# A change to a kernel

A Trainium2 kernel in raw Bass. Each change is traced through the code before it is run; then its result is given, and at the end why.

## The inputs

From the reference program:

~~~python
kernel_name = 'mk_macaron_d1_jaxref_r8_663ae5'
_drawn_inputs = setup_inputs
def setup_inputs(seed: int=0):
    np.random.seed(seed)
    _w = jnp.asarray
    def _L0_attn_setup():
        import jax, jax.numpy as jnp
        import numpy as np
        import math
        DIM_EMB = 128
        DIM_QK = 128
        DIM_V = 128
        NORM_FACT = 1.0 / math.sqrt(DIM_EMB)
        key = jax.random.key(seed)
        k0, k1, k2, k3 = jax.random.split(key, 4)
        x = jax.random.normal(k0, (4, 512, DIM_EMB), dtype=jnp.float32)
        s = 1.0 / math.sqrt(DIM_EMB)
        Wq = jax.random.uniform(k1, (DIM_QK, DIM_EMB), jnp.float32, -s, s)
        Wk = jax.random.uniform(k2, (DIM_QK, DIM_EMB), jnp.float32, -s, s)
        Wv = jax.random.uniform(k3, (DIM_V, DIM_EMB), jnp.float32, -s, s)
        return {'x': x, 'Wq': Wq, 'Wk': Wk, 'Wv': Wv}
    _L0_attn_in = _L0_attn_setup()
    def _L0_ffn_setup():
        import jax, jax.numpy as jnp
        import numpy as np
        TOP_K = 8
        key = jax.random.key(seed)
        ks = jax.random.split(key, 6)
        B, S, D, F, E = (2, 128, 128, 64, 64)
        x = jax.random.normal(ks[0], (B, S, D), dtype=jnp.float32)
        centroids = jax.random.normal(ks[1], (E, D), dtype=jnp.float32) * 0.05
        expert_biases = jnp.zeros((E,), dtype=jnp.float32)
        Ws_up = jax.random.normal(ks[2], (D, F), dtype=jnp.float32) / np.sqrt(D)
        Ws_down = jax.random.normal(ks[3], (F, D), dtype=jnp.float32) / np.sqrt(F)
        W_up = jax.random.normal(ks[4], (E, D, F), dtype=jnp.float32) / np.sqrt(D)
        W_down = jax.random.normal(ks[5], (E, F, D), dtype=jnp.float32) / np.sqrt(F)
        return {'x': x, 'centroids': centroids, 'expert_biases': expert_biases, 'Ws_up': Ws_up, 'Ws_down': Ws_down, 'W_up': W_up, 'W_down': W_down}
    _L0_ffn_in = _L0_ffn_setup()
    _d = {'L0_attn_x': _L0_attn_in['x'], 'L0_attn_Wq': _L0_attn_in['Wq'], 'L0_attn_Wk': _L0_attn_in['Wk'], 'L0_attn_Wv': _L0_attn_in['Wv'], 'L0_ffn_centroids': _L0_ffn_in['centroids'], 'L0_ffn_expert_biases': _L0_ffn_in['expert_biases'], 'L0_ffn_Ws_up': _L0_ffn_in['Ws_up'], 'L0_ffn_Ws_down': _L0_ffn_in['Ws_down'], 'L0_ffn_W_up': _L0_ffn_in['W_up'], 'L0_ffn_W_down': _L0_ffn_in['W_down']}
    _x0 = _d['L0_attn_x']
    _d['L0_attn_x'] = jax.random.normal(jax.random.fold_in(jax.random.key(seed), 1), (1, 2048, 128), dtype=_x0.dtype)
    del _x0
    return _d
def setup_inputs(seed=0):
    import zlib
    import numpy as np
    out = dict(_drawn_inputs(seed))
    spreads = {'L0_ffn_expert_biases': (0.0, 0.1)}
    factors = {}
    for name, (base, spread) in spreads.items():
        noise = np.random.default_rng([zlib.crc32(name.encode()), seed]).standard_normal(out[name].shape)
        drawn = base * np.exp(spread * noise) if base else spread * noise
        out[name] = jnp.asarray(drawn.astype(out[name].dtype))
    for name, factor in factors.items():
        out[name] = (out[name] * factor).astype(out[name].dtype)
    return out
~~~

## The kernel

This version passes the check below. Parts that the changes do not touch are left out, as marked.

~~~python
import itertools
from contextlib import ExitStack
import concourse.bass as bass
from concourse import mybir
F32 = mybir.dt.float32
F32R = mybir.dt.float32r
ALU = mybir.AluOpType
ACT = mybir.ActivationFunctionType
AX = mybir.AxisListType.X
P = 128
CH = 512
TPC = CH // P
EPS = 1e-5
TOP = 8
LAG = 4
# ... lines 16 to 26 stand in the diff
TINY = 1e-15
def macaron_kernel(nc, x_d, wup_d, wdn_d, wsup_d, wsdn_d, cent_d, bias_d, wq_d, wk_d, wv_d, gates_d, out_d):
    T, D = x_d.shape
    E = cent_d.shape[1]
    F = wsup_d.shape[1]
    assert D == P and 2 * F == P and 2 * E == P and T % CH == 0
    NT = T // P
    NCH = T // CH
    PAIRS = E // 2
    UNITS = PAIRS + 1
    NQ = NT // GT
    GW = GT * P
# ... lines 39 to 42 left out
    PW = E * F // WP
    x_v = x_d.rearrange("(t p) d -> p t d", p=P)
    out_v = out_d.rearrange("(t p) d -> p t d", p=P)
    with ExitStack() as ctx:
        def sb(name, shape, dt=F32, stack=ctx):
            return stack.enter_context(nc.sbuf_tensor(name, shape, dt))
        def sem(name):
            return ctx.enter_context(nc.semaphore(name))
        x = sb("x", [P, NT, D])
        ident = sb("ident", [P, P])
        spread = sb("spread", [P, E], F32R)
        wup = [sb("wup_hi", [P, E * F], F32R), sb("wup_lo", [P, E * F], F32R)]
        wdn = [sb("wdn_hi", [P, PAIRS, D], F32R), sb("wdn_lo", [P, PAIRS, D], F32R)]
        early = ctx.enter_context(ExitStack())
        xnT_b = [sb("xnT_hi_b", [P, 2, CH], F32R, early)]
# ... lines 58 to 63 stand in the diff
        v = [sb("v_hi", [P, NT, D], F32R), sb("v_lo", [P, NT, D], F32R)]
        SM = E + F + 2 * D
        small = [sb("small_hi", [P, SM], F32R), sb("small_lo", [P, SM], F32R)]
# ... lines 67 to 72 stand in the diff
        LOADED = E + F + D
        cwT = sb("cwT", [P, CH], F32R)
        stat = sb("stat", [P, 2, TPC, 6])
        mv = sb("mv", [P, 2, TPC, 2])
        rs = sb("rs", [P, 2, 4, TPC])
        rec = sb("rec", [P, TPC, E])
        sil = sb("sil", [P, TPC, E])
        rest = sb("rest", [P, TPC, E])
        top = sb("top", [P, TPC, TOP])
        wsum = sb("wsum", [P, 2, TPC])
        cw2 = sb("cw2", [P, TPC, 2 * E])
        ffn = ctx.enter_context(ExitStack())
        sel = sb("sel", [P, EARLY, 2, F], F32R, ffn)
        gates = sb("gates", [E, CH], F32, ffn)
        wide = sb("wide", [P, NB, CH], F32, ffn)
        xnT_a = [sb("xnT_hi_a", [P, 2, CH], F32R, ffn), sb("xnT_lo_a", [P, 2, CH], F32R, ffn)]
        xn_a = sb("xn_a", [P, TPC, D], F32, ffn)
        biased_a, aff_a = sb("biased_a", [P, TPC, E], F32, ffn), sb("aff_a", [P, TPC, E], F32, ffn)
        gated = sb("gated", [P, NG, CH], F32, ffn)
        with ExitStack() as first:
            raw = sb("raw", [P, NR, PW], F32, first)
# ... lines 94 to 102 stand in the diff
        biased, aff = [biased_a, biased_b], [aff_a, aff_b]
        pT = [sb("pT_hi", [P, 2, NT, GW], F32R), sb("pT_lo", [P, 2, NT, GW], F32R)]
        prow = sb("prow", [P, T])
        pmax = sb("pmax", [P, KB])
# ... lines 107 to 109 left out
        oT = [sb("oT_hi", [P, GW], F32R), sb("oT_lo", [P, GW], F32R)]
        bank = [ctx.enter_context(nc.psum_tensor(f"bank{i}", [P, CH], F32)) for i in range(4)]
        lrow = ctx.enter_context(nc.psum_tensor("lrow", [P, 4 * CH], F32))
        hid = [lrow[:, i * CH:(i + 1) * CH] for i in range(NH)]
        gate = [bank[3][:, :], bank[1][:, :]]
        yacc = [bank[0], bank[1]]
# ... lines 116 to 122 stand in the diff
        s_id, s_spread = sem("ident_made"), sem("spread_made")
        s_wh, s_wl = sem("small_hi_made"), sem("small_lo_made")
        s_whi = sem("weight_piece_hi")
        s_w = sem("weight_piece_split")
        s_sel = sem("sel_piece_made")
        s_gates, s_gout = sem("gates_copied"), sem("gates_stored")
        s_wide = [sem(f"gates_spread{i}") for i in range(NB)]
        s_hid, s_gate = sem("hidden_ready"), sem("gate_ready")
        s_silu, s_gated = sem("silu_done"), sem("gated_done")
        s_ghi, s_glo, s_glop = sem("gated_hi_done"), sem("gated_lo_done_dve"), sem("gated_lo_done_pool")
        s_down = sem("down_done")
        s_dve = sem("dve_step")
        p_st, p_rs, p_xn, p_xT, p_hi, p_lo = (sem("p_" + n) for n in ("stats", "rstd", "xn", "xT", "hi", "lo"))
        p_aff, p_affs, p_bias, p_max, p_sil, p_top, p_w, p_inv, p_cw, p_cwT, p_cwr = (
            sem("p_" + n) for n in ("aff", "aff_read", "biased", "max", "sil", "top", "w", "inv", "cw", "cwT", "cwT_read"))
        e_y, e_yT, e_x, e_st, e_rs, e_xn, e_xT, e_hi, e_lo = (
            sem("e_" + n) for n in ("y", "yT", "x", "stats", "rstd", "xn", "xT", "hi", "lo"))
        e_pr, e_prhi, e_prlo = sem("e_proj"), sem("e_proj_hi"), sem("e_proj_lo")
        e_vhi, e_v = sem("e_value_hi"), sem("e_value_lo")
        w_T, w_hi, w_lo, w_A, w_Ahi, w_Alo = (sem("w_" + n) for n in ("turned", "turned_hi", "turned_lo", "qk", "qk_hi", "qk_lo"))
        a_l, a_mx, a_exp, a_t, a_thi, a_tlo = (sem("a_" + n) for n in ("logits", "max", "exp", "pT", "pT_hi", "pT_lo"))
        a_o, a_oc, a_ol, a_oT, a_x = (sem("a_" + n) for n in ("o", "o_hi", "o_lo", "oT", "x"))
# ... lines 145 to 171 left out
        def flat(t):
            return t[:, :, :].rearrange("p t d -> p (t d)")
# ... lines 174 to 182 left out
        def wait_hid_free(eng, U):
            if on_pool(U % UNITS):
                eng.wait_ge(s_gated, nth_gated(U % UNITS, U // UNITS))
            else:
                wait_low(eng, U)
        def piece(k, part):
            w = (wup[part], flat(wdn[part]))[k % 2]
            return w[:, (k // 2) * PW:(k // 2 + 1) * PW]
        block = ctx.enter_context(nc.Block())
        @block.sync
# ... lines 193 to 203 stand in the diff
                    sp.wait_ge(s_w, k - NR + 1)
                src = (wup_d, wdn_d)[k % 2][:, (k // 2) * PW:(k // 2 + 1) * PW]
                sp.dma_start(raw[:, k % NR, :], src).then_inc(s_raw[k % NR], 16)
            for k in range(PRE + NR):
# ... lines 208 to 210 left out
            def store_gates(n):
                sp.wait_ge(s_gates, n + 1)
                sp.dma_start(gates_d[n], gates[:, :]).then_inc(s_gout, 16)
            pieces = iter(range(PRE + NR, 2 * WP))
            for n in range(2 * NCH):
                if n % NCH == 0:
                    store_gates(n)
                sp.wait_ge(s_gout, 16 * (n + 1))
# ... lines 219 to 238 left out
        def _(pool):
            steps = [0]
            def link(ins):
                steps[0] += 1
                ins.then_inc(s_pool, 1)
                pool.wait_ge(s_pool, steps[0])
            def rstd(k, n, stats, done):
                pool.wait_ge(stats, n + 1)
# ... lines 247 to 249 left out
            def piece_lo(k):
                pool.wait_ge(s_whi, k + 1)
                nc.gpsimd.tensor_tensor(piece(k, 1), raw[:, k % NR, :], piece(k, 0).bitcast(F32), ALU.subtract).then_inc(s_w, 1)
            def weights(n):
                pool.wait_ge(p_sil, n + 1)
                pool.wait_ge(p_top, n + 1)
                link(nc.gpsimd.tensor_tensor(rec[:, :, :], rec[:, :, :], sil[:, :, :], ALU.mult))
                nc.gpsimd.tensor_tensor(rec[:, :, :], rec[:, :, :], rest[:, :, :], ALU.mult).then_inc(p_w, 1)
            def normed_weights(n):
                pool.wait_ge(p_inv, n + 1)
                inv = wsum[:, 1, :].unsqueeze(2).to_broadcast([P, TPC, E])
                nc.gpsimd.tensor_tensor(cw2[:, :, 0:E], rec[:, :, :], inv, ALU.mult).then_inc(p_cw, 1)
            def value_parts(c):
                pool.wait_ge(e_xn, TPC * (c + 1))
# ... lines 264 to 277 stand in the diff
                            piece_lo(k)
                    for u in range(UNITS):
                        if on_pool(u):
                            low_part(nc.gpsimd, n * UNITS + u).then_inc(s_glop, 1)
                        if n == 0 and u % 2 == 0 and PRE + u // 2 < 2 * WP:
# ... lines 283 to 298 left out
        def _(act):
            def silu_unit(u, n):
                U = n * UNITS + u
                m = P if u else F
                act.wait_ge(s_hid, U + 1)
                dst = hid[U % NH]
                if early_unit(u, n):
                    if nth_gated(u, n) > NB:
                        act.wait_ge(s_gated, nth_gated(u, n) - NB)
                    dst = wide[:, slot_of(u, n), :]
                nc.scalar.activation(dst[0:m, :], hid[U % NH][0:m, :], ACT.Silu).then_inc(s_silu, 1)
            def hi_unit(u, n):
                U = n * UNITS + u
                m = P if u else F
                if u:
                    act.wait_ge(s_gated, nth_gated(u, n))
# ... lines 315 to 317 left out
                    act.wait_ge(s_down, U - NGP + 1)
                nc.scalar.copy(gpart[0][0:m, U % NGP, :], gated_at(U)[0:m, :]).then_inc(s_ghi, 1)
            def pro_hi(n):
# ... lines 321 to 327 stand in the diff
                if n % NCH == 0:
                    nc.scalar.copy(cwT[:, :], mp[:, :]).then_inc(p_cwr, 1)
                if n:
                    act.wait_ge(s_gout, 16 * n)
                nc.scalar.copy(gates[:, :], mp[0:E, :]).then_inc(s_gates, 1)
# ... lines 333 to 337 left out
            def epi_hi(c):
                act.wait_ge(e_xT, c + 1)
                nc.scalar.copy(chunk(kT, c)[0], mq[:, :]).then_inc(e_hi, 1)
            def epi_proj_hi(c):
                act.wait_ge(e_pr, c + 1)
                nc.scalar.copy(chunk(qT, c)[0], proj_bank(c)).then_inc(e_prhi, 1)
            def turned_hi():
                act.wait_ge(w_T, 1)
                nc.scalar.copy(qT[0][:, 0:2 * D], bank[1][:, 0:2 * D]).then_inc(w_hi, 1)
            def qk_hi():
                act.wait_ge(w_A, 1)
                nc.scalar.copy(wqk[0], bank[1][:, 2 * D:3 * D]).then_inc(w_Ahi, 1)
            def piece_hi(k):
                act.wait_ge(s_raw[k % NR], 16 * (k // NR + 1))
                nc.scalar.copy(piece(k, 0), raw[:, k % NR, :]).then_inc(s_whi, 1)
# ... lines 353 to 360 stand in the diff
            for f in range(2):
                for c in range(NCH):
# ... lines 363 to 381 stand in the diff
                        if u or c:
                            hi_unit(*((u - 1, n) if u else (UNITS - 1, n - 1)))
                        if c + 1 < NCH:
                            if u == 9:
                                pro_hi(n + 1)
                            if u == 15:
                                pro_sil(n + 1)
                            if u == 25:
                                pro_cwT(n + 1)
                        if c:
                            if u == 5:
                                epi_y(n - 1)
                            if f == 0 and u == 21:
# ... lines 395 to 401 stand in the diff
                        epi_y(n)
                        if f == 0:
                            epi_hi(c)
                if f == 0:
                    def exp_bank(t, j):
# ... lines 407 to 410 left out
                        nc.scalar.activation(prow[:, j * CH:(j + 1) * CH], lrow[:, j * CH:(j + 1) * CH], ACT.Exp,
                                             bias=nmax[:, t % 2:t % 2 + 1], accum_out=psums[:, t, j:j + 1]).then_inc(a_exp, 1)
                    def turn_hi(t, q):
                        act.wait_ge(a_t, 4 * t + q + 1)
                        if t // GT >= 2 and t % GT == 0 and q == 0:
                            act.wait_ge(a_o, t // GT - 1)
                        nc.scalar.copy(pT[0][:, t // GT % 2, 4 * q:4 * q + 4, t % GT * P:(t % GT + 1) * P],
                                       tb[q % 2][:, :].rearrange("p (k n) -> p k n", n=P)).then_inc(a_thi, 1)
                    def o_copy(g):
# ... lines 420 to 422 left out
                        nc.scalar.copy(oT[0][:, :], ob[g % 2][:, 0:GW]).then_inc(a_oc, 1)
# ... lines 424 to 436 left out
                        if t == 0:
                            epi_proj_hi(NCH - 1)
                    pro_sil(NCH)
# ... lines 440 to 446 stand in the diff
        def _(dve):
            steps = [0]
            def link(ins):
                steps[0] += 1
                ins.then_inc(s_dve, 1)
                dve.wait_ge(s_dve, steps[0])
# ... lines 453 to 470 left out
            def raw_stats(k, c, tiles):
                for i in tiles:
                    ins = nc.vector.bn_stats(stat[:, k, i, :], x[:, c * TPC + i, :])
                return ins
            def stats(k, c, done, tiles=range(TPC)):
                link(raw_stats(k, c, tiles))
                for i in range(TPC):
                    ins = nc.vector.bn_aggr(mv[:, k, i, :], stat[:, k, i, :])
                ins.then_inc(done, 1)
            def normed(k, n, c, dst, ready, done, tiles=range(TPC)):
                if 0 in tiles:
                    dve.wait_ge(ready, n + 1)
                    ve, y, t, r = (rs[:, k, i, :] for i in range(4))
                    link(nc.vector.tensor_tensor(t, y, ve, ALU.mult))
                    link(nc.vector.scalar_tensor_tensor(out=t, in0=t, scalar=-0.5, in1=y, op0=ALU.mult, op1=ALU.mult))
                    link(nc.vector.scalar_tensor_tensor(out=r, in0=t, scalar=1.5, in1=y, op0=ALU.add, op1=ALU.mult))
                for i in tiles:
                    nc.vector.tensor_scalar(dst[:, i, :], x[:, c * TPC + i, :], mv[:, k, i, 0:1],
                                            rs[:, k, 3, i:i + 1], ALU.subtract, ALU.mult).then_inc(done, 1)
            def pro_lo(n):
                dve.wait_ge(p_hi, n + 1)
                hi, lo = (a[:, n % 2, :] for a in xnT[n // NCH])
                nc.vector.tensor_tensor(lo, mp[:, :], hi.bitcast(F32), ALU.subtract).then_inc(p_lo, 1)
            def bc(ap):
                return ap.unsqueeze(1).to_broadcast([P, TPC, E])
            def pro_aff(n, step):
                f = n // NCH
                ps = mp[:, 0:TPC * E].rearrange("p (t e) -> p t e", e=E)
                if step == 0:
                    dve.wait_ge(p_aff, n + 1)
                    link(nc.vector.tensor_scalar(rec[:, :, :], ps, 0.0, 2 * TINY, ALU.is_ge, ALU.mult))
                    nc.vector.scalar_tensor_tensor(out=aff[f][:, :, :], in0=ps, scalar=TINY, in1=rec[:, :, :],
                                                   op0=ALU.subtract, op1=ALU.add).then_inc(p_affs, 1)
                else:
                    nc.vector.tensor_tensor(biased[f][:, :, :], ps, bc(bias[:, :]), ALU.add).then_inc(p_bias, 1)
# ... lines 506 to 515 stand in the diff
                if step == 2:
                    dve.wait_ge(p_max, n + 1)
                    for i in range(TPC):
# ... lines 519 to 535 stand in the diff
                link(nc.vector.tensor_scalar(wsum[:, 0, :], wsum[:, 0, :], 1e-8, None, ALU.add))
                nc.vector.reciprocal(wsum[:, 1, :], wsum[:, 0, :]).then_inc(p_inv, 1)
            def epi_x(n, c):
                dve.wait_ge(e_yT, n + 1)
                nc.vector.tensor_tensor(x[:, c * TPC:(c + 1) * TPC, :], x[:, c * TPC:(c + 1) * TPC, :],
                                        mq[:, :].rearrange("p (t d) -> p t d", d=D), ALU.add).then_inc(e_x, 1)
            def epi_lo(c):
                dve.wait_ge(e_hi, c + 1)
                hi, lo = chunk(kT, c)
                nc.vector.tensor_tensor(lo, mq[:, :], hi.bitcast(F32), ALU.subtract).then_inc(e_lo, 1)
            def epi_proj_lo(c):
                dve.wait_ge(e_prhi, c + 1)
                hi, lo = chunk(qT, c)
                nc.vector.tensor_tensor(lo, proj_bank(c), hi.bitcast(F32), ALU.subtract).then_inc(e_prlo, 1)
            def turned_lo():
                dve.wait_ge(w_hi, 1)
                nc.vector.tensor_tensor(qT[1][:, 0:2 * D], bank[1][:, 0:2 * D], qT[0][:, 0:2 * D].bitcast(F32), ALU.subtract).then_inc(w_lo, 1)
            def qk_lo():
                dve.wait_ge(w_Ahi, 1)
                nc.vector.tensor_tensor(wqk[1], bank[1][:, 2 * D:3 * D], wqk[0].bitcast(F32), ALU.subtract).then_inc(w_Alo, 1)
# ... lines 556 to 558 left out
            def max_bank(t, j):
                dve.wait_ge(a_l, KB * t + j + 1)
                return nc.vector.reduce_max(pmax[:, j:j + 1], lrow[:, j * CH:(j + 1) * CH], AX)
            def row_max(t):
                if t >= 2:
# ... lines 564 to 570 stand in the diff
                for c in range(NCH):
# ... lines 572 to 593 stand in the diff
                            if u == 0:
                                if f == 0:
                                    dve.wait_ge(s_x[c + 1], 16)
                                raw_stats(0, c + 1, (0, 1))
# ... lines 598 to 617 left out
                        if c:
                            if u == 9:
                                epi_x(n - 1, c - 1)
                            if f == 0:
                                if u == 10:
                                    epi_stats(c - 1)
                                if u == 16:
                                    if c > 1:
                                        dve.wait_ge(e_v, c - 1)
                                    normed(1, c - 1, c - 1, xn2, e_rs, e_xn, (0, 1))
                                if u == 17:
                                    normed(1, c - 1, c - 1, xn2, e_rs, e_xn, (2, 3))
                                if u == 21:
# ... lines 631 to 637 stand in the diff
                        epi_x(n, c)
                        if f == 0:
                            epi_stats(c)
# ... lines 641 to 648 left out
                if f == 0:
                    def turn_lo(t, q):
# ... lines 651 to 653 left out
                        at = (slice(None), t // GT % 2, slice(4 * q, 4 * q + 4), slice(t % GT * P, (t % GT + 1) * P))
                        nc.vector.tensor_tensor(pT[1][at], tb[q % 2][:, :].rearrange("p (k n) -> p k n", n=P),
                                                pT[0][at].bitcast(F32), ALU.subtract).then_inc(a_tlo, 1)
# ... lines 657 to 665 left out
                    def add_o(g):
                        dve.wait_ge(a_oT, g + 1)
                        inverse(g)
                        for i in range(GT):
                            ins = nc.vector.scalar_tensor_tensor(
# ... lines 671 to 673 left out
                    for t in range(NT):
# ... lines 675 to 694 left out
                        if t == T_AFF:
                            pro_aff(NCH, 0)
                            pro_aff(NCH, 1)
                        if t > T_AFF:
                            pro_top(NCH, t - T_AFF - 1)
                    for j in range(KB):
                        turn_lo(NT - 1, j)
# ... lines 702 to 707 stand in the diff
                    add_o(NQ - 1)
                    dve.wait_ge(a_x, NQ)
        @block.tensor
        def _(pe):
            def product(out, a, b):
                nc.tensor.matmul(out, a[0], b[1], start=True, stop=False)
                nc.tensor.matmul(out, a[1], b[0], start=False, stop=False)
                return nc.tensor.matmul(out, a[0], b[0], start=False, stop=True)
            def up(u, n):
# ... lines 717 to 722 left out
                product(hid[U % NH][0:P if u else F, :], w, [a[:, n % 2, :] for a in xnT[n // NCH]]).then_inc(s_hid, 1)
            def spread_gate(u, n):
                if early_unit(u, n):
                    if u > 2:
                        pe.wait_ge(s_gated, nth_gated(u - 2, n))
                    if u == 1:
# ... lines 729 to 736 stand in the diff
                U = n * UNITS + u
                m = P if u else F
                if n == 0 and u and (u - 1) % (PAIRS // WP) == 0:
# ... lines 740 to 751 left out
            def turn(src, ps, done):
                for i in range(TPC):
                    ins = nc.tensor.transpose(ps[:, i * P:(i + 1) * P], src[:, i * P:(i + 1) * P], ident[:, :])
                ins.then_inc(done, 1)
            def turn_tiles(src, ps, ready, n, done):
                for i in range(TPC):
                    pe.wait_ge(ready, TPC * n + i + 1)
                    ins = nc.tensor.transpose(ps[:, i * P:(i + 1) * P], src[:, i, :], ident[:, :])
                ins.then_inc(done, 1)
            def pro_xT(n):
                if n:
                    pe.wait_ge(s_gates, n)
                turn_tiles(xn[n // NCH], mp, p_xn, n, p_xT)
            def pro_aff(n):
                pe.wait_ge(p_lo, n + 1)
                for i in range(TPC):
                    ins = product(mp[:, i * E:(i + 1) * E], [a[:, n % 2, i * P:(i + 1) * P] for a in xnT[n // NCH]], cen)
                ins.then_inc(p_aff, 1)
            def pro_cw(n):
# ... lines 771 to 773 left out
                else:
                    for i in range(TPC):
                        ins = nc.tensor.transpose(mp[0:E, i * P:(i + 1) * P], cw2[:, i, 0:E], ident[:, :])
                    ins.then_inc(p_cwT, 1)
            def epi_yT(n):
# ... lines 779 to 781 left out
                elif n == 0:
                    pe.wait_ge(s_gated, EARLY)
                else:
                    pe.wait_ge(e_x, n)
                turn(yT, mq, e_yT)
            def epi_xT(c):
                turn_tiles(xn2, mq, e_xn, c, e_xT)
            def epi_proj(c):
# ... lines 790 to 822 stand in the diff
                            down(u - LAG, n)
                        elif c:
                            down(UNITS - LAG + u, n - 1)
# ... lines 826 to 832 left out
                        if c:
                            if u == 8:
                                epi_yT(n - 1)
                            if f == 0:
                                if u == 20:
# ... lines 838 to 844 stand in the diff
                            down(u, n)
                        if f == 0:
                            pe.wait_ge(e_prlo, 1)
# ... lines 848 to 857 left out
                if f == 0:
                    def turn_p(t, q):
                        pe.wait_ge(a_exp, KB * t + q + 1)
                        if 4 * t + q >= 2:
                            pe.wait_ge(a_tlo, 4 * t + q - 1)
# ... lines 863 to 869 stand in the diff
                            if k == 0 and g == 0:
                                pe.wait_ge(e_prlo, NCH)
                                pe.wait_ge(e_v, NCH)
                            if k == 0 and g >= 2:
                                pe.wait_ge(a_x, g - 1)
                            if k % 4 == 0:
                                pe.wait_ge(a_tlo, 4 * (GT * g + GT - 1) + k // 4 + 1)
# ... lines 877 to 880 left out
                            ins = nc.tensor.matmul(o, v[0][:, k, :], p[0], start=False, stop=(k == NT - 1))
                            if k == NT - 1:
                                ins.then_inc(a_o, 1)
                    def turn_o(g):
                        pe.wait_ge(a_ol, g + 1)
                        for i in range(GT):
                            ins = product(ob[g % 2][:, GW + i * D:GW + (i + 1) * D],
# ... lines 888 to 891 left out
                    for t in range(NT):
                        g = t // GT
                        at = t % GT * half
                        for j, n_k in enumerate(SHARE):
# ... lines 896 to 898 left out
                            if j == KB - 1:
# ... lines 900 to 904 left out
                                if t == T_AFF:
                                    pe.wait_ge(a_tlo, 4 * (t - 1) + 3)
                                    pro_aff(NCH)
                            if g:
                                weigh(g - 1, range(at, at + n_k))
                                at += n_k
                    for j in range(KB):
# ... lines 912 to 918 stand in the diff
                    pro_cw(NCH)
def kernel(L0_attn_x, L0_attn_Wq, L0_attn_Wk, L0_attn_Wv, L0_ffn_centroids, L0_ffn_expert_biases,
           L0_ffn_Ws_up, L0_ffn_Ws_down, L0_ffn_W_up, L0_ffn_W_down):
# ... lines 922 to 948 left out
~~~

## The check

Each version is built for the chip and then run in the instruction-level simulator with its race detector on. The run must end, and the outputs must be finite and agree with the reference within bounds. A version can fail by a data race, a semaphore race, a deadlock, NaN or inf, wrong values, a read of memory that it has not written, or a refusal by the build. The simulator fills memory that was never written with NaN and refuses most reads of bytes that still belong to an earlier tile.

## Change 1, to the kernel above

~~~diff
--- before.py
+++ after.py
@@ -16,11 +16,12 @@
 NG, NGP = 3, 5
 NH = 4
 NB = 6
-EARLY = 4
+EARLY = 6
 STORE = 30
 GT = 2
 PRE = 8
-LEAD = 2
+LEADS = (4, 2)
+WARM = 5
 T_XT, T_AFF = 12, 13
 SHARE = (0, 0, 1, 7)
 LOWEST = -3.4e38
@@ -58,6 +59,9 @@
         xn_b, _ = sb("xn_b", [P, TPC, D], F32, early), sb("gap_b", [P, CH], F32, early)
         xnT_b.append(sb("xnT_lo_b", [P, 2, CH], F32R, early))
         biased_b, aff_b = sb("biased_b", [P, TPC, E], F32, early), sb("aff_b", [P, TPC, E], F32, early)
+        early_rest = sb("early_rest", [P, CH], F32, early)
+        raw_qk = sb("raw_qk", [P, 2 * D], F32, early)
+        raws, rawd = sb("raws", [P, E + F + D], F32, early), sb("rawd", [F, D], F32, early)
         early.close()
         qT = [sb("qT_hi", [P, T], F32R), sb("qT_lo", [P, T], F32R)]
         kT = [sb("kT_hi", [P, T], F32R), sb("kT_lo", [P, T], F32R)]
@@ -67,6 +71,7 @@
         wsdn = [sb("wsdn_hi", [F, D], F32R), sb("wsdn_lo", [F, D], F32R)]
         bias = sb("bias", [P, E])
         mhalf = sb("mhalf", [P, TPC])
+        eps = sb("eps", [P, 4])
         cen = [s[:, 0:E] for s in small]
         wsup = [s[:, E:E + F] for s in small]
         wv, wqk = ([s[:, E + F + i * D:E + F + (i + 1) * D] for s in small] for i in range(2))
@@ -94,9 +99,6 @@
         gap = sb("gap", [P, 2, CH], F32, ffn)
         yT = sb("yT", [P, CH], F32, ffn)
         xn2 = sb("xn2", [P, TPC, D], F32, ffn)
-        with ExitStack() as first:
-            raws = sb("raws", [P, E + F + 3 * D], F32, first)
-            rawd = sb("rawd", [F, D], F32, first)
         gpart = [sb("gpart_hi", [P, NGP, CH], F32R, ffn), sb("gpart_lo", [P, NGP, CH], F32R, ffn)]
         ffn.close()
         xnT, xn = [xnT_a, xnT_b], [xn_a, xn_b]
@@ -116,7 +118,10 @@
         mp, mq = bank[2], bank[3]
         tb, ob = [bank[2], bank[3]], [bank[0], bank[1]]
         s_x = [sem(f"x_in{c}") for c in range(NCH)]
-        s_small, s_bias = sem("small_in"), sem("bias_in")
+        s_x0b = sem("x_in0_second_half")
+        s_small, s_value, s_qk, s_bias = sem("small_in"), sem("value_in"), sem("qk_in"), sem("bias_in")
+        s_eps, s_zero = sem("eps_made"), sem("cw_zeroed")
+        f_xT, f_hi, f_lo, f_bias = (sem("first_" + n) for n in ("xT", "hi", "lo", "biased"))
         s_raw = [sem(f"raw_in{i}") for i in range(NR)]
         s_out = sem("out_stored")
         s_pool = sem("pool_step")
@@ -193,11 +198,9 @@
         def _(sp):
             def load_x(c):
                 sp.dma_start(x[:, c * TPC:(c + 1) * TPC, :], x_v[:, c * TPC:(c + 1) * TPC, :]).then_inc(s_x[c], 16)
-            load_x(0)
-            for src, lo, n in ((cent_d, 0, E), (wsup_d, E, F), (wv_d, E + F, D),
-                               (wq_d, LOADED, D), (wk_d, LOADED + D, D)):
+            sp.dma_start(x[:, 0:2, :], x_v[:, 0:2, :]).then_inc(s_x[0], 16)
+            for src, lo, n in ((cent_d, 0, E), (wsup_d, E, F)):
                 sp.dma_start(raws[:, lo:lo + n], src).then_inc(s_small, 16)
-            sp.dma_start(rawd[:, :], wsdn_d).then_inc(s_small, 16)
             sp.dma_start(bias[:, :], bias_d.partition_broadcast(P)).then_inc(s_bias, 16)
             def load_piece(k):
                 if k >= NR:
@@ -264,14 +267,16 @@
                 nc.gpsimd.tensor_copy(values(c, 0), xn2[:, :, :]).then_inc(e_vhi, 1)
                 pool.wait_ge(e_vhi, c + 1)
                 nc.gpsimd.tensor_tensor(values(c, 1), xn2[:, :, :], values(c, 0).bitcast(F32), ALU.subtract).then_inc(e_v, 1)
+            nc.gpsimd.memset(eps[:, 0:1], EPS).then_inc(s_eps, 1)
             link(nc.gpsimd.memset(ident[:, :], 0.0))
             nc.gpsimd.affine_select(out=ident[:, :], in_=ident[:, :], compare_op=ALU.not_equal, fill=1.0,
                                     base=0, pattern=[[-1, P]], channel_multiplier=1).then_inc(s_id, 1)
+            nc.gpsimd.memset(cw2[:, :, E:2 * E], 0.0).then_inc(s_zero, 1)
             link(nc.gpsimd.memset(mhalf[:, :], -0.5))
             for f in range(2):
                 for c in range(NCH):
                     n = f * NCH + c
-                    if c == 0:
+                    if n == NCH:
                         rstd(0, n, p_st, p_rs)
                     if n == 0:
                         for k in range(PRE):
@@ -321,7 +326,7 @@
                 act.wait_ge(p_xT, n + 1)
                 nc.scalar.copy(xnT[n // NCH][0][:, n % 2, :], mp[:, :]).then_inc(p_hi, 1)
             def pro_sil(n):
-                act.wait_ge(p_affs, n + 1)
+                act.wait_ge(p_affs, n)
                 nc.scalar.activation(sil[:, :, :], aff[n // NCH][:, :, :], ACT.Silu).then_inc(p_sil, 1)
             def pro_cwT(n):
                 act.wait_ge(p_cwT, n + 1)
@@ -353,8 +358,23 @@
             def make_sel():
                 cols = spread[:, 0:2 * EARLY].bitcast(F32).rearrange("p (i e) -> p i e", e=2)
                 nc.scalar.copy(sel[:, :, :, :], cols.unsqueeze(3).to_broadcast([P, EARLY, 2, F])).then_inc(s_sel, 1)
-            act.wait_ge(s_small, 16 * 6)
-            nc.scalar.copy(small[0][:, 0:LOADED], raws[:, 0:LOADED]).then_inc(s_wh, 1)
+            def first_hi(h):
+                act.wait_ge((f_xT, p_xT)[h], 1)
+                nc.scalar.copy(xnT[0][0][:, 0, h * GW:(h + 1) * GW], (mp, mq)[h][:, 0:GW]).then_inc((f_hi, p_hi)[h], 1)
+            act.dma_start(x[:, 2:TPC, :], x_v[:, 2:TPC, :]).then_inc(s_x0b, 16)
+            act.dma_start(raws[:, E + F:LOADED], wv_d).then_inc(s_value, 16)
+            act.dma_start(rawd[:, :], wsdn_d).then_inc(s_value, 16)
+            for i, src in enumerate((wq_d, wk_d)):
+                act.dma_start(raw_qk[:, i * D:(i + 1) * D], src).then_inc(s_qk, 16)
+            act.wait_ge(s_eps, 1)
+            nc.scalar.activation(eps[:, 1:2], eps[:, 0:1], ACT.Sqrt)
+            act.wait_ge(s_small, 16 * 2)
+            nc.scalar.copy(small[0][:, 0:E + F], raws[:, 0:E + F]).then_inc(s_wh, 1)
+            act.wait_ge(p_st, 1)
+            nc.scalar.activation(rs[:, 0, 0, :], mv[:, 0, :, 1], ACT.Sqrt, bias=eps[:, 0:1]).then_inc(p_rs, 1)
+            nc.scalar.activation(eps[:, 2:3], eps[:, 0:1], ACT.Sigmoid)
+            act.wait_ge(s_value, 16 * 2)
+            nc.scalar.copy(small[0][:, E + F:LOADED], raws[:, E + F:LOADED]).then_inc(s_wh, 1)
             nc.scalar.copy(wsdn[0][:, :], rawd[:, :]).then_inc(s_wh, 1)
             act.wait_ge(s_spread, 1)
             make_sel()
@@ -363,19 +383,22 @@
                     n = f * NCH + c
                     if c == 0:
                         if f == 0:
+                            first_hi(0)
+                            first_hi(1)
                             piece_hi(0)
-                            pro_hi(n)
-                            for k in range(1, 6):
+                            piece_hi(1)
+                            act.wait_ge(f_bias, 1)
+                            nc.scalar.activation(flat(sil), bank[0][:, 0:TPC * E], ACT.Sigmoid).then_inc(p_sil, 1)
+                            nc.scalar.activation(eps[:, 3:4], eps[:, 0:1], ACT.Silu)
+                            for u in range(LEADS[0]):
+                                silu_unit(u, n)
+                                if u:
+                                    piece_hi(u + 1)
+                            pro_cwT(n)
+                            for k in range(LEADS[0] + 1, PRE):
                                 piece_hi(k)
-                            pro_sil(n)
-                            for k in range(6, PRE):
-                                piece_hi(k)
-                            for u in range(LEAD):
-                                silu_unit(u, n)
-                            turned_hi()
-                            pro_cwT(n)
                     for u in range(UNITS):
-                        if c or u >= LEAD:
+                        if c or u >= LEADS[f]:
                             silu_unit(u, n)
                         if n == 0 and u % 2 == 0 and PRE + u // 2 < 2 * WP:
                             piece_hi(PRE + u // 2)
@@ -395,7 +418,9 @@
                                 epi_hi(c - 1)
                             if f == 0 and u == 25:
                                 epi_proj_hi(c - 1)
-                        if n == 0 and u == 10:
+                        if n == 0 and u == 13:
+                            turned_hi()
+                        if n == 0 and u == 16:
                             qk_hi()
                     if c == NCH - 1:
                         hi_unit(UNITS - 1, n)
@@ -440,7 +465,7 @@
                     o_copy(NQ - 2)
                     make_sel()
                     o_copy(NQ - 1)
-                    for u in range(LEAD):
+                    for u in range(LEADS[1]):
                         silu_unit(u, NCH)
                     pro_cwT(NCH)
         @block.vector
@@ -506,10 +531,10 @@
             def pro_top(n, step):
                 b = biased[n // NCH]
                 if step == 0:
-                    dve.wait_ge(p_affs, n + 1)
+                    dve.wait_ge(p_affs, n)
                     nc.vector.reciprocal(rec[:, :, :], aff[n // NCH][:, :, :])
                 if step == 1:
-                    dve.wait_ge(p_bias, n + 1)
+                    dve.wait_ge(p_bias, n)
                     for i in range(TPC):
                         ins = nc.vector.max(top[:, i, :], b[:, i, :])
                     ins.then_inc(p_max, 1)
@@ -519,17 +544,48 @@
                         ins = nc.vector.match_replace(rest[:, i, :], top[:, i, :], b[:, i, :], LOWEST)
                     link(ins)
                     nc.vector.tensor_tensor(rest[:, :, :], rest[:, :, :], b[:, :, :], ALU.not_equal).then_inc(p_top, 1)
-            def first_weights(n):
+            def first_normed():
+                dve.wait_ge(p_rs, 1)
+                link(nc.vector.reciprocal(rs[:, 0, 3, :], rs[:, 0, 0, :]))
+                for i in range(TPC):
+                    nc.vector.tensor_scalar(xn[0][:, i, :], x[:, i, :], mv[:, 0, i, 0:1],
+                                            rs[:, 0, 3, i:i + 1], ALU.subtract, ALU.mult).then_inc(p_xn, 1)
+            def first_lo(h):
+                dve.wait_ge((f_hi, p_hi)[h], 1)
+                hi, lo = (a[:, 0, h * GW:(h + 1) * GW] for a in xnT[0])
+                nc.vector.tensor_tensor(lo, (mp, mq)[h][:, 0:GW], hi.bitcast(F32), ALU.subtract).then_inc((f_lo, p_lo)[h], 1)
+            def first_top():
+                b = biased[0]
+                dve.wait_ge(s_bias, 16)
+                dve.wait_ge(p_aff, 1)
+                nc.vector.tensor_tensor(b[:, :, :], bank[0][:, 0:TPC * E].rearrange("p (t e) -> p t e", e=E),
+                                        bc(bias[:, :]), ALU.add).then_inc(f_bias, 1)
+                dve.wait_ge(f_bias, 1)
+                for i in range(TPC):
+                    ins = nc.vector.max(top[:, i, :], b[:, i, :])
+                ins.then_inc(p_max, 1)
+                dve.wait_ge(p_max, 1)
+                for i in range(TPC):
+                    ins = nc.vector.match_replace(rest[:, i, :], top[:, i, :], b[:, i, :], LOWEST)
+                ins.then_inc(p_top, 1)
+            def first_chosen():
+                dve.wait_ge(p_sil, 1)
+                dve.wait_ge(p_top, 1)
+                nc.vector.scalar_tensor_tensor(out=rec[:, :, :], in0=rest[:, :, :], scalar=LOWEST, in1=sil[:, :, :],
+                                               op0=ALU.is_equal, op1=ALU.mult).then_inc(p_w, 1)
+            def chosen(n):
                 dve.wait_ge(p_sil, n + 1)
                 dve.wait_ge(p_top, n + 1)
                 link(nc.vector.tensor_tensor(rec[:, :, :], rec[:, :, :], sil[:, :, :], ALU.mult))
                 nc.vector.tensor_tensor(rec[:, :, :], rec[:, :, :], rest[:, :, :], ALU.mult).then_inc(p_w, 1)
+            def first_weights(n):
                 pro_sum(n)
                 dve.wait_ge(p_inv, n + 1)
                 inv = wsum[:, 1, :].unsqueeze(2).to_broadcast([P, TPC, E])
-                nc.vector.tensor_tensor(rest[:, :, :].bitcast(F32R), rec[:, :, :], inv, ALU.mult)
+                few = 2 * EARLY
+                nc.vector.tensor_tensor(rest[:, :, 0:few].bitcast(F32R), rec[:, :, 0:few], inv[:, :, 0:few], ALU.mult)
                 link(nc.vector.tensor_tensor(cw2[:, :, 0:E], rec[:, :, :], inv, ALU.mult))
-                nc.vector.tensor_tensor(cw2[:, :, E:2 * E], cw2[:, :, 0:E], rest[:, :, :], ALU.subtract).then_inc(p_cw, 1)
+                nc.vector.tensor_tensor(cw2[:, :, E:E + few], cw2[:, :, 0:few], rest[:, :, 0:few], ALU.subtract).then_inc(p_cw, 1)
             def pro_sum(n):
                 dve.wait_ge(p_w, n + 1)
                 link(nc.vector.tensor_reduce(wsum[:, 0, :], rec[:, :, :], AX, ALU.add))
@@ -564,7 +620,9 @@
                     dve.wait_ge(a_exp, KB * (t - 1))
                 nc.vector.tensor_reduce(nmax[:, t % 2:t % 2 + 1], pmax[:, :], AX, ALU.max, negate=True).then_inc(a_mx, 1)
             dve.wait_ge(s_x[0], 16)
-            stats(0, 0, p_st)
+            raw_stats(0, 0, (0, 1))
+            dve.wait_ge(s_x0b, 16)
+            stats(0, 0, p_st, (2, 3))
             dve.wait_ge(s_id, 1)
             nc.vector.tensor_tensor(spread[:, :], ident[:, 0:E], ident[:, E:2 * E], ALU.add).then_inc(s_spread, 1)
             for f in range(2):
@@ -572,22 +630,20 @@
                     n = f * NCH + c
                     if c == 0:
                         if f == 0:
-                            normed(0, n, 0, xn[f], p_rs, p_xn)
-                            dve.wait_ge(s_wh, 2)
-                            for parts, whole, n_in in ((small, raws, LOADED), (wsdn, rawd, D)):
-                                nc.vector.tensor_tensor(parts[1][:, 0:n_in], whole[:, 0:n_in], parts[0][:, 0:n_in].bitcast(F32),
+                            first_normed()
+                            for k, (parts, whole, lo, hi) in enumerate((
+                                    (small, raws, 0, E + F), (small, raws, E + F, LOADED), (wsdn, rawd, 0, D))):
+                                dve.wait_ge(s_wh, k + 1)
+                                nc.vector.tensor_tensor(parts[1][:, lo:hi], whole[:, lo:hi], parts[0][:, lo:hi].bitcast(F32),
                                                         ALU.subtract).then_inc(s_wl, 1)
-                            dve.wait_ge(s_bias, 16)
-                            pro_lo(n)
-                            pro_aff(n, 0)
-                            pro_aff(n, 1)
-                            for step in range(3):
-                                pro_top(n, step)
+                            first_lo(0)
+                            first_lo(1)
+                            first_top()
+                            first_chosen()
+                            dve.wait_ge(s_zero, 1)
                             first_weights(n)
                     for u in range(UNITS):
                         gate_unit(u, n)
-                        if n == 0 and u == 1:
-                            turned_lo()
                         if u or c:
                             lo_unit(*((u - 1, n) if u else (UNITS - 1, n - 1)))
                         if c + 1 < NCH:
@@ -631,7 +687,9 @@
                                     epi_lo(c - 1)
                                 if u == 25:
                                     epi_proj_lo(c - 1)
-                        if n == 0 and u == 11:
+                        if n == 0 and u == 14:
+                            turned_lo()
+                        if n == 0 and u == 17:
                             qk_lo()
                     if c == NCH - 1:
                         lo_unit(UNITS - 1, n)
@@ -702,6 +760,7 @@
                         if j == 1:
                             pro_top(NCH, 2)
                     lo_o(NQ - 2)
+                    chosen(NCH)
                     first_weights(NCH)
                     add_o(NQ - 2)
                     lo_o(NQ - 1)
@@ -729,8 +788,8 @@
                         pe.wait_ge(s_sel, n // NCH + 1)
                         if n:
                             pe.wait_ge(a_tlo, 4 * NT)
-                    if u == 2:
-                        pe.wait_ge(*((a_x, NQ) if n else (w_lo, 1)))
+                    if u == 2 and n:
+                        pe.wait_ge(a_x, NQ)
                     one = sel[:, u - 1, :, :].rearrange("p e f -> p (e f)")
                     nc.tensor.matmul(gate[(u + 1) % 2], one, cwT[:, :], start=True, stop=True).then_inc(s_gate, 1)
             def down(u, n):
@@ -790,33 +849,49 @@
                 pe.wait_ge(e_lo, c + 1)
                 product(proj_bank(c), wqk, chunk(kT, c)).then_inc(e_pr, 1)
             def turn_weights():
+                pe.wait_ge(s_qk, 16 * 2)
+                pe.wait_ge(s_gated, EARLY)
                 for i in range(2):
-                    ins = nc.tensor.transpose(bank[1][:, i * D:(i + 1) * D], raws[:, LOADED + i * D:LOADED + (i + 1) * D], ident[:, :])
+                    ins = nc.tensor.transpose(bank[1][:, i * D:(i + 1) * D], raw_qk[:, i * D:(i + 1) * D], ident[:, :])
                 ins.then_inc(w_T, 1)
             def qk_weights():
-                pe.wait_ge(s_gated, EARLY)
+                pe.wait_ge(w_lo, 1)
                 product(bank[1][:, 2 * D:3 * D], wqT, wkT).then_inc(w_A, 1)
             def logits(t, j):
                 if t:
                     pe.wait_ge(a_exp, KB * (t - 1) + j + 1)
                 product(lrow[:, j * CH:(j + 1) * CH], [a[:, t * P:(t + 1) * P] for a in qT],
                         [a[:, j * CH:(j + 1) * CH] for a in kT]).then_inc(a_l, 1)
+            def first_xT():
+                for i in range(TPC):
+                    h, at = i // GT, i % GT * P
+                    pe.wait_ge(p_xn, i + 1)
+                    ins = nc.tensor.transpose((mp, mq)[h][:, at:at + P], xn[0][:, i, :], ident[:, :])
+                    if i % GT == GT - 1:
+                        ins.then_inc((f_xT, p_xT)[h], 1)
+            def first_aff():
+                pe.wait_ge(s_wl, 3)
+                for i in range(TPC):
+                    pe.wait_ge((f_lo, p_lo)[i // GT], 1)
+                    ins = product(bank[0][:, i * E:(i + 1) * E], [a[:, 0, i * P:(i + 1) * P] for a in xnT[0]], cen)
+                ins.then_inc(p_aff, 1)
             pe.wait_ge(s_id, 1)
+            for i in range(WARM):
+                nc.tensor.matmul(bank[1][:, 0:GW], ident[:, :], ident[:, :].unsqueeze(1).to_broadcast([P, GW // P, P]),
+                                 start=True, stop=True)
             for f in range(2):
                 for c in range(NCH):
                     n = f * NCH + c
                     if n == 0:
-                        pro_xT(n)
-                        pe.wait_ge(s_wl, 2)
-                        pro_aff(n)
-                        for u in range(LEAD):
+                        first_xT()
+                        first_aff()
+                        for u in range(LEADS[0]):
                             up(u, n)
-                        turn_weights()
                         pro_cw(n)
                     if c == 0:
                         pe.wait_ge(p_cwr, f + 1)
                     for u in range(UNITS):
-                        if c or u >= LEAD:
+                        if c or u >= LEADS[f]:
                             up(u, n)
                         spread_gate(u, n)
                         if u >= LAG:
@@ -838,7 +913,9 @@
                                     epi_xT(c - 1)
                                 if u == 24:
                                     epi_proj(c - 1)
-                        if n == 0 and u == 8:
+                        if n == 0 and u == 12:
+                            turn_weights()
+                        if n == 0 and u == 15:
                             qk_weights()
                     if c == NCH - 1:
                         for u in range(UNITS - LAG, UNITS):
@@ -863,7 +940,7 @@
                         if q == 0 and t == T_XT:
                             pe.wait_ge(p_lo, NCH + 1)
                         if q == 0 and t == T_AFF:
-                            pe.wait_ge(p_bias, NCH + 1)
+                            pe.wait_ge(p_bias, NCH)
                         turn(prow[:, q * CH:(q + 1) * CH], tb[q % 2], a_t)
                     def weigh(g, ks):
                         for k in ks:
@@ -912,7 +989,7 @@
                         turn_p(NT - 1, j)
                     weigh(NQ - 1, range(NT))
                     turn_o(NQ - 2)
-                    for u in range(LEAD):
+                    for u in range(LEADS[1]):
                         up(u, NCH)
                         if u == 1:
                             turn_o(NQ - 1)
~~~

### Trace

1. Hunks in order.
   - Constants: EARLY 4→6, LEAD→LEADS=(4,2), WARM=5.
   - Early region: gains early_rest, raw_qk, raws and rawd. raws and rawd leave the ffn region. eps is new.
   - Semaphores: s_x0b, s_value, s_qk, s_eps, s_zero and four f_*.
   - SP: loads half of chunk 0, cent and wsup.
   - Pool: eps, a zero memset of cw2's upper half, and rstd only at NCH.
   - ACT: own DMAs, Sqrt statistic, Sigmoid weights, new piece order, turned_hi at u=13, qk_hi at u=16, p_affs waits one lower.
   - DVE: first_* functions, `chosen`, 12-wide low part, turned_lo at u=14, qk_lo at u=17.
   - PE: warm matmuls into bank[1], first_xT into mp/mq, first_aff into bank[0], turn_weights at u=12, qk at u=15, p_bias wait NCH.

2. Early overlay, bytes per partition: xnT_hi_b 0–4096, xn_b to 6144, gap_b to 8192, xnT_lo_b to 12288, biased_b to 13312, aff_b to 14336, early_rest to 16384, raw_qk to 17408, raws to 18432, rawd to 18944. qT_hi is 0–8192, qT_lo 8192–16384, kT_hi 16384–24576. turned_hi and turned_lo write 0–1024 and 8192–9216, clear of raw_qk. The first write over raw_qk and raws is epi_hi(0) at n=1, u=21. It waits e_xT from a PE transpose after turn_weights and after `pe.wait_ge(s_wl, 3)`.

3. Does the larger sel break an overlay in the ffn region? sel is 0–3072, gates to 5120, wide to 17408. pT_hi parity 0 ends at 16384, so wide's last 1 KiB lies on parity 1, k=0, which g=7 uses. sel for f=1 is written after o_copy(6) and lies within parity 0. wide is written by silu_unit after s_hid, whose matmul follows weigh(7) on PE; matmuls complete in order. The DMAs into wide follow gates, which follow pro_cw(NCH), also later on PE. The region's printed sizes, with gap, yT and xn2 standing over raw, sum to 64512, under pT's 65536.

4. First load. s_x[0] reaches 16 for tiles 0–1 and s_x0b 16 for tiles 2–3. DVE waits each before its bn_stats. s_small, s_value and s_qk are each awaited only at their full total of 32. DVE reads raws after s_wh 1, 2 and 3, which ACT raises after the DMA waits.

5. Statistics. p_st=1, then ACT writes rs[:,0,0] = sqrt(var+eps) after s_eps, then p_rs=1, then reciprocal to rs[:,0,3] through link. Pool overwrites rs for n=1 only after p_st=2, which DVE raises after its read. Pool's printed guard becomes `if n == NCH`, so p_rs is not raised twice.

6. PSUM in the start. Transposes 0,1 go to mp and 2,3 to mq. ACT reads mp after f_xT while PE writes mq, another bank. DVE reads mp after f_hi, possibly while ACT reads mq, again another bank. Product i waits f_lo or p_lo. For bank[0], DVE reads after p_aff and ACT's Sigmoid waits f_bias, so the two readers do not meet. PE next writes bank[0] in down at u=4, behind p_cwr, which follows p_cw, p_w and p_sil. mq is next written by spread_gate(1), and mp by pro_cw, both behind first_lo.

7. Values. Old rec·sil was silu(a)/a = sigmoid(a), times the chosen mask. The new form is (rest == LOWEST)·sigmoid. match_replace writes LOWEST as an immediate and the compare uses the same one; the Trainium skill states that an immediate is fp32, so both round alike. At NCH the removed products reappear in `chosen(NCH)` before first_weights, so p_w reaches 5.

8. Low parts. few=12. sel column pair u−1 reads experts 2(u−1) and 2(u−1)+1, at most 11 for u=6. Columns E+12 and above are zero from Pool, awaited by s_zero. normed_weights writes only 0:E. The low part reads rest after the linked, later DVE instruction.

9. Counts. First-pass p_affs and p_bias are never raised, so pro_aff(n) leaves n: 1 at n=1, 4 at NCH=4. The waits are n, n and NCH. f_bias covers n=0. p_hi, p_lo, p_xT, p_max, p_top, p_sil, p_w, p_inv and p_cw each rise once in the start. p_xn rises four times. No printed wait keeps an old count.

10. Pieces on ACT: 0, 1, then 2, 3, 4 inside silu units 1–3, then 5, 6, 7; all eight in order. The ends of the loops require 2·WP ≤ 25, so WP is at most 8 among divisors of 32, and up(1..3) need only piece 0. Pool makes piece 0's low part after s_whi=1, already raised. SP's load of piece 11 needs s_w=8, hence piece_hi(7) after pro_cwT(0). At n=0 that call has no s_gout wait, so no cycle.

11. Lead of four. hid has four slots, so up(0..3) reuse none. up(4) waits for unit 0, finished at DVE u=1 after spread_gate(1), already issued. Spread at u=5 and 6 waits nth_gated of 3 and 4.

12. bank[1] in n=0. Warm matmuls precede any other use and only read ident after s_id. Removing the w_lo wait at u=2 could expose the turned weights, but turn_weights now comes at u=12 behind s_gated≥6. Then ACT at 13, DVE at 14 (waits w_hi), PE at 15 (waits w_lo), ACT at 16, DVE at 17. PE at 15 depends on DVE at 14, whose unit 14 was already issued by up(14), and hi_unit(13) on ACT needs s_down≥9 while down(11) has been issued. No cycle appears. Down for n=1 into bank[1] needs low parts made after qk_lo.

13. Warm operand: ident broadcast to [P,2,128] against a 256-column output. Element counts match and 256 fits one bank. Whether the builder wants equal ranks is not printed. The SP code that fills wide and counts s_wide for EARLY=6 is left out, and so are slot_of and early_unit.

14. Weighing: every printed chain closes. The riskiest new access is bank[0] shared by the router logits, Sigmoid and yacc; `act.wait_ge(f_bias, 1)` and `pe.wait_ge(p_cwr, f + 1)` close it. What remains is the unseen EARLY-dependent code. The forecast is that the version should pass.

Verdict before the run: it passes the check (chance of passing: 77 in 100).

### Result

The version passed the check. It also gave the right result on a Trainium2 chip.

## Why change 1 passed

A near version failed with a data race:

~~~text
RaceCondition: Single-core race (core 0)
WRITE(raw) without proper synchronization with prior op READ(raws) which is Activation instruction #10, but this WRITE is only synchronized with Activation instructions through #0. The current op is SDMA packets on HWDGE queue of SP (qSPDynamicHW) engines 0,1,2,3,4,5,6,7,8,9,10,11,12,13,14,15 (#7 on engine 0).
Prior Instruction I-1364 : ACT TensorCopy wait:S[value_in]>=32 out=[dt.float32r@small_hi_set+128:[[384, 128], [1, 128]]] in=[dt.float32@raws_set+128:[[256, 128], [1, 128]]]  update:S[small_hi_made]++1
[cut]
~~~

From that version to this one:

~~~diff
--- before.py
+++ after.py
@@ -62,4 +62,5 @@
         early_rest = sb("early_rest", [P, CH], F32, early)
         raw_qk = sb("raw_qk", [P, 2 * D], F32, early)
+        raws, rawd = sb("raws", [P, E + F + D], F32, early), sb("rawd", [F, D], F32, early)
         early.close()
         qT = [sb("qT_hi", [P, T], F32R), sb("qT_lo", [P, T], F32R)]
@@ -96,10 +97,7 @@
         with ExitStack() as first:
             raw = sb("raw", [P, NR, PW], F32, first)
-        gap = sb("gap", [P, CH + CH // 2], F32, ffn)
+        gap = sb("gap", [P, 2, CH], F32, ffn)
         yT = sb("yT", [P, CH], F32, ffn)
         xn2 = sb("xn2", [P, TPC, D], F32, ffn)
-        with ExitStack() as first:
-            raws = sb("raws", [P, LOADED], F32, first)
-            rawd = sb("rawd", [F, D], F32, first)
         gpart = [sb("gpart_hi", [P, NGP, CH], F32R, ffn), sb("gpart_lo", [P, NGP, CH], F32R, ffn)]
         ffn.close()
~~~

The easiest place to break was the staging buffer `raws`. SP fills `raw` with `load_piece`, whose only printed wait stands under `if k >= NR`, so the first loads are held by nothing ACT does. ACT reads `raws[:, E + F:LOADED]` late, after `act.wait_ge(s_value, 16 * 2)`.

The near version placed `raws` in the ffn region behind a `gap` of `CH + CH // 2` columns. That is 3072 + 2048 + 2048 = 7168 bytes past the start of `raw`. The message names the pair: an SP DMA WRITE(raw) against that ACT copy, input `raws_set+128`, width 128. Those bytes would be 7680 to 8192 past `raw`'s start, likely its last slot. NR and WP are not printed, but the reported clash shows that the buffers overlapped.

Here `raws, rawd = sb("raws", [P, E + F + D], F32, early), ...` takes them to bytes 17408 to 18944 of the early region, away from `raw`. Their next tenant is `kT_hi` (16384 to 24576), first written by `epi_hi(0)` behind `e_xT`. That PE work follows `pe.wait_ge(s_wl, 3)`, which DVE raises after ACT's copies. The rule, that shared bytes need an ordering between the last read and the next write, comes from the message and the code. In the kernel before the change, the 4096-byte `gap` set `raws` at 8192, likely just past `raw`.

The trace in hindsight. The forecast was right. Step 2 decides most: its offsets recount to 18944, and its `kT` ordering closes the new home of `raws`. It never compares `raws` with `raw`, the pair that raced in the near version, and step 14 names `bank[0]` as riskiest instead. Step 3's sum recounts to 64512 against 65536.

Step 10's "SP's load of piece 11 needs s_w=8" assumes NR = 4, which is not printed; steps 11 and 12 lean partly on left-out wait helpers. The result settles step 13's doubts for this run: the broadcast ident operand is accepted, and the hidden gate-spreading code works with `EARLY = 6`.

To carry over. When a change moves or resizes staging buffers in overlaid regions and splits their loads over two queues, compute each buffer's byte range and check that any DMA issued without a wait lands clear of data another engine still has to read.
